# A change to a kernel

A Trainium2 kernel in raw Bass. Each change is traced through the code before it is run; then its result is given, and at the end why.

## The inputs

From the reference program:

~~~python
kernel_name = 'mk_metaformer_d1_conv_nchw2048_r4_ada68d'
_drawn_inputs = setup_inputs
def setup_inputs(seed: int=0):
    np.random.seed(seed)
    _w = jnp.asarray
    def _rec_inputs():
        import jax
        import jax.numpy as jnp
        _gk = jax.random.key(seed)
        x = -7.109e-05 + 0.9999 * jax.random.normal(jax.random.fold_in(_gk, 1), (8, 512, 16, 16), jnp.float32)
        return x
    x = _rec_inputs()
    def _L0_conv_setup():
        import jax, jax.numpy as jnp
        import numpy as np
        BN_EPS = 1e-05
        key = jax.random.key(seed)
        k1, k2 = jax.random.split(key)
        B, C, H, W = (8, 512, 16, 16)
        x = jax.random.normal(k1, (B, C, H, W), dtype=jnp.float32)
        cfc_w = jax.random.normal(k2, (C, 3), dtype=jnp.float32) * 0.1
        bn_w = jnp.ones((C,), dtype=jnp.float32)
        bn_b = jnp.zeros((C,), dtype=jnp.float32)
        return {'x': x, 'cfc_w': cfc_w, 'bn_w': bn_w, 'bn_b': bn_b}
    _L0_conv_all = _L0_conv_setup()
    _L0_conv_in = {k: v for k, v in _L0_conv_all.items() if k in ('cfc_w', 'bn_w', 'bn_b')}
    del _L0_conv_all
    def _L0_ffn_setup():
        import jax, jax.numpy as jnp
        import numpy as np
        def _glu(x, wg, wu, wd):
            return jax.nn.silu(x @ wg) * (x @ wu) @ wd
        key = jax.random.key(seed)
        ks = jax.random.split(key, 8)
        B, S, H, I, E = (4, 512, 512, 512, 8)
        s = 0.02
        return {'hidden_states': jax.random.normal(ks[0], (B, S, H), jnp.float32), 'router_w': jax.random.normal(ks[1], (E, H), jnp.float32) * s, 'w1': jax.random.normal(ks[2], (E, H, I), jnp.float32) * s, 'v1': jax.random.normal(ks[3], (E, H, I), jnp.float32) * s, 'w2': jax.random.normal(ks[4], (E, I, H), jnp.float32) * s, 'shared_gate': jax.random.normal(ks[5], (I, H), jnp.float32) * s, 'shared_up': jax.random.normal(ks[6], (I, H), jnp.float32) * s, 'shared_down': jax.random.normal(ks[7], (H, I), jnp.float32) * s}
    _L0_ffn_all = _L0_ffn_setup()
    _L0_ffn_in = {k: v for k, v in _L0_ffn_all.items() if k in ('router_w', 'w1', 'v1', 'w2', 'shared_gate', 'shared_up', 'shared_down')}
    del _L0_ffn_all
    return {'x': x, 'L0_conv_cfc_w': _L0_conv_in['cfc_w'], 'L0_conv_bn_w': _L0_conv_in['bn_w'], 'L0_conv_bn_b': _L0_conv_in['bn_b'], 'L0_ffn_router_w': _L0_ffn_in['router_w'], 'L0_ffn_w1': _L0_ffn_in['w1'], 'L0_ffn_v1': _L0_ffn_in['v1'], 'L0_ffn_w2': _L0_ffn_in['w2'], 'L0_ffn_shared_gate': _L0_ffn_in['shared_gate'], 'L0_ffn_shared_up': _L0_ffn_in['shared_up'], 'L0_ffn_shared_down': _L0_ffn_in['shared_down']}
def setup_inputs(seed=0):
    import zlib
    import numpy as np
    out = dict(_drawn_inputs(seed))
    spreads = {'L0_conv_bn_w': (1.0, 0.6), 'L0_conv_bn_b': (0.0, 0.522)}
    factors = {'L0_ffn_router_w': 2.829, 'L0_ffn_w1': 2.685}
    for name, (base, spread) in spreads.items():
        noise = np.random.default_rng([zlib.crc32(name.encode()), seed]).standard_normal(out[name].shape)
        drawn = base * np.exp(spread * noise) if base else spread * noise
        out[name] = jnp.asarray(drawn.astype(out[name].dtype))
    for name, factor in factors.items():
        out[name] = (out[name] * factor).astype(out[name].dtype)
    return out
~~~

## The kernel

This version passes the check below. Parts that the changes do not touch are left out, as marked.

~~~python
from contextlib import ExitStack
import concourse.bass as bass
from concourse import mybir
F32 = mybir.dt.float32
F32R = mybir.dt.float32r
BF16 = mybir.dt.bfloat16
I32 = mybir.dt.int32
U32 = mybir.dt.uint32
ALU = mybir.AluOpType
ACT = mybir.ActivationFunctionType
AX_X = mybir.AxisListType.X
ds = bass.ds
P = 128
# ... lines 14 to 16 left out
BIG = 2.0 ** 100
MEAN, STD, MAX = range(3)
GATE, UP, DOWN = range(3)
HI, LO = range(2)
RING = 4
SEARCH_FROM, SEARCH_TO = -24.0, 24.0
# ... lines 23 to 28 stand in the diff
FLAG_COL, COLS = 12, 16
def program(nc, B, x_tok, conv_par, router, weights, xn_d, z_d, out):
    T, C = x_tok.shape
    TPB = T // B
    NT = T // P
    KC = C // P
    E = router.shape[1] // KC
# ... lines 36 to 44 stand in the diff
        def ps(name, shape, dt=F32):
            return ctx.enter_context(nc.psum_tensor(name, shape, dt))
        def sem(name):
            return ctx.enter_context(nc.semaphore(name))
        x_sb = sb("x_sb", [P, NT, C])
        w_parts = sb("w_parts", [P, 2, 3, 2, KC, C], F32R)
        w_raw = sb("w_raw", [P, 3, KC, C])
        xT = sb("xT", [P, RING, 2, KC, P], F32R)
        tiles = sb("tiles", [P, RING, C])
        hidden = sb("hidden", [P, 2, C])
        hT = sb("hT", [P, 2, 2, KC, P], F32R)
        diag = sb("diag", [P, 2, C], F32R)
        scratch = sb("scratch", [P, 2176])
        xg = tiles
        zg = x_sb[:, 0:RING, :]
        ident = sb("ident", [P, P])
        ones = sb("ones", [P, P])
# ... lines 62 to 69 stand in the diff
        pidx = sb("pidx", [P, 2])
        tile_start = sb("tile_start", [P, NT])
# ... lines 72 to 79 stand in the diff
        bn_parts = sb("bn_parts", [P, 4, 6])
        tok_mv = sb("tok_mv", [P, NT, 2])
        tok_rstd = sb("tok_rstd", [P, NT])
        tok_shift = sb("tok_shift", [P, NT])
# ... lines 84 to 98 stand in the diff
        slotinfo = sb("slotinfo", [P, 3, NB])
        tokidx = sb("tokidx", [P, NB], U32)
        scatidx = sb("scatidx", [P, NB], U32)
        rtmp = tiles[:, :, :].rearrange("p a c -> p (a c)")
        tab = scratch[0:1, 1024:1024 + (NB + 1) * COLS].bitcast(I32).rearrange("p (b c) -> p b c", c=COLS)
        GU = ps("GU", [P, 4, C])
        th = ps("th", [P, C])
        tx = ps("tx", [P, C])
        yb = ps("yb", [P, C])
        mb = ps("mb", [P, C])
        x_in = [sem(f"x_in{b}") for b in range(B)]
        conv_in = sem("conv_in")
        router_in = sem("router_in")
        w_in = [sem(f"w_in{k}") for k in range(3)]
        whi = sem("whi")
        wlo = sem("wlo")
        dve_own = sem("dve_own")
        pool_own = sem("pool_own")
        iotas = sem("iotas")
        consts = sem("consts")
# ... lines 119 to 121 left out
        aT_ready = sem("aT_ready")
        bank_measured = sem("bank_measured")
# ... lines 124 to 139 stand in the diff
        diag_ready = sem("diag_ready")
        gates_spread = sem("gates_spread")
# ... lines 142 to 150 left out
        xn_out = [sem(f"xn_out{u}") for u in range(RING)]
        tx_done = sem("tx_done")
# ... lines 153 to 175 left out
        slots_ready = sem("slots_ready")
        tables = sem("tables")
        RANKS, COUNTS = slice(0, NT * E), slice(NT * E, NT * E + E)
        SLOTS = slice(COUNTS.stop, COUNTS.stop + FIELDS * NB)
        block = ctx.enter_context(nc.Block())
        def gu(parity, which):
            return GU[:, 2 * parity + which, :]
        def wset(q, k, part, kc):
# ... lines 184 to 189 stand in the diff
            return buf[:, ds(t, 1), :].rearrange("p a c -> p (a c)")
        def chosen_flat():
            at = 2 * NT * E + 2 * NT
            return rtmp[:, at:at + NT * E // 2].bitcast(BF16)
# ... lines 194 to 220 left out
        def _(sp):
            def load_w(q, k):
                src = weights[q, k] if isinstance(q, int) else weights[ds(q, 1), k, :, :].rearrange("a p n -> (a p) n")
                sp.dma_start(w_raw[:, k, :, :].rearrange("p k c -> p (k c)"), src).then_inc(w_in[k], 16)
            xv = x_tok.rearrange("(b t p) c -> b p t c", p=P, t=2)
            for b in range(B):
                sp.dma_start(x_sb[:, 2 * b:2 * b + 2, :], xv[b]).then_inc(x_in[b], 16)
            sp.dma_start(conv[:, :], conv_par).then_inc(conv_in, 16)
            sp.dma_start(router_w[:, :, :], router.rearrange("p (k e) -> p k e", k=KC)).then_inc(router_in, 16)
            for k in range(3):
                load_w(0, k)
            for k in range(3):
                sp.wait_ge(wlo, k + 1)
                load_w(1, k)
            def store_xn(t, u):
                sp.wait_ge(xn_ready, t + 1)
                sp.dma_start(xn_d[ds(t * P, P), :], tiles[:, u, :]).then_inc(xn_out[u], 16)
            def store_z(t):
                sp.wait_ge(y_used, t + 1)
# ... lines 240 to 246 stand in the diff
            for k in range(3):
                if k == DOWN:
                    for t in range(NT - RING, NT - 1):
                        store_z(t)
                sp.wait_ge(wlo, 3 + k + 1)
                load_w(2, k)
            store_z(NT - 1)
            with sp.Fori(3, NSETS) as q:
                for k in range(3):
                    sp.wait_ge(wlo, q * 3 + (k - 2))
                    load_w(q, k)
        @block.gpsimd
        def _(pool):
            n_own = [0]
            def own(ins):
                n_own[0] += 1
                ins.then_inc(pool_own, 1)
                pool.wait_ge(pool_own, n_own[0])
            pool.iota(iota_i[:, :], pattern=[[1, P]], base=0, channel_multiplier=0).then_inc(iotas, 1)
            pool.iota(pidx_i[:, :], pattern=[[0, 2]], base=0, channel_multiplier=1).then_inc(iotas, 1)
            pool.memset(powers[:, 0, :], -0.5).then_inc(consts, 1)
            pool.memset(powers[:, 1, :], 0.5).then_inc(consts, 1)
            pool.memset(powers[:, 2, :], -1.0).then_inc(consts, 1)
# ... lines 270 to 293 stand in the diff
                r, m = tok_rstd[:, 2 * b:2 * b + 2], tok_shift[:, 2 * b:2 * b + 2]
                pool.tensor_scalar(m, tok_mv[:, 2 * b:2 * b + 2, 0], -1.0, None, ALU.mult).then_inc(pool_own, 1)
                n_own[0] += 1
                own(pool.tensor_scalar(r, tok_mv[:, 2 * b:2 * b + 2, 1], LN_C_EPS, None, ALU.add))
                own(pool.tensor_tensor(r, r, powers[:, 0, 0:2], ALU.pow))
                pool.tensor_tensor(m, m, r, ALU.mult).then_inc(rstd_a, 1)
            def channel_std(b):
                pool.wait_ge(squares, 2 * (b + 1))
                own(pool.tensor_scalar(z[:, b, 2:4], z[:, b, 2:4], 1.0 / (TPB - 1), None, ALU.mult))
                pool.wait_ge(bank_measured, 2 * b + 1)
                own(pool.tensor_scalar(z[:, b, 0:2], stats[:, b, 0:2, STD], float(TPB) / (TPB - 1), None, ALU.mult))
                pool.tensor_tensor(stats[:, b, :, STD], z[:, b, :], powers[:, 1, 0:KC], ALU.pow).then_inc(std_done, 1)
            for b in range(B):
                token_rstd(b)
                if b >= 2:
                    channel_std(b - 2)
# ... lines 310 to 320 stand in the diff
                if not (isinstance(b, int) and b == 0):
                    pool.wait_ge(gates_spread, b * 2 + (part - 1))
                src = parts[:, b, :] if isinstance(b, int) else parts[:, ds(b, 1), :].rearrange("p a k -> p (a k)")
                pool.tensor_tensor(diag[:, part, :].rearrange("p (k c) -> p k c", k=KC),
                                   ident[:, :].unsqueeze(1).to_broadcast([P, KC, P]),
                                   src.unsqueeze(2).to_broadcast([P, KC, P]), ALU.mult).then_inc(diag_ready, 1)
            def rstd_tile(t, u):
                pool.wait_ge(stats_b, t + 1)
                r = x1_rstd[:, u:u + 1]
                pool.tensor_tensor(r, x1_mv[:, u, 1:2], eps[:, 0:1], ALU.add).then_inc(x1_eps, 1)
# ... lines 331 to 335 left out
            spread_diag(1, HI)
            spread_diag(1, LO)
            rstd_tile(0, 0)
            rstd_tile(1, 1)
            spread_diag(2, HI)
# ... lines 341 to 347 stand in the diff
                        for part in (HI, LO):
                            spread_diag(j * 2 + (3 + u // 2), part)
            split_lo(1, GATE)
# ... lines 351 to 368 left out
            for u in range(RING):
                pool.wait_ge(xn_out[u], 16 * (NT // RING))
            pool.wait_ge(tx_done, NT)
# ... lines 372 to 380 left out
            def fetch_x(b):
                pool.wait_ge(tx_done, NT + b - RING + 1)
# ... lines 383 to 406 left out
        def _(act):
            def split_hi(raw, hi):
                act.activation(hi, raw, ACT.Copy).then_inc(whi, 1)
            act.wait_ge(consts, N_CONSTS)
            act.activation(warm[:, 0:1], eps[:, 0:1], ACT.Sigmoid).then_inc(warmed, 1)
            def token_norm(b):
# ... lines 413 to 415 left out
                for t in (2 * b, 2 * b + 1):
                    act.activation(tiles[:, t % RING, :], x_sb[:, t, :], ACT.Identity, bias=tok_shift[:, t:t + 1],
                                   scale=tok_rstd[:, t:t + 1]).then_inc(a_ready, 1)
            def channel_squares(b):
                aT = GU[:, 2 * (b % 2) + 1, :].rearrange("p (k t) -> p k t", t=TPB)
                junk = scratch[:, P:P + 8 * TPB].rearrange("p (a i k t) -> p a i k t", a=2, i=2, k=2)
# ... lines 422 to 424 left out
                for k in range(2):
                    act.activation(junk[:, b % 2, 0, k, :], aT[:, k, :], ACT.Copy, scale=-1.0 / TPB,
                                   accum_out=neg_mean[:, b, k:k + 1]).then_inc(means, 1)
                act.wait_ge(means, 2 * (b + 1))
                for k in range(2):
                    act.activation(junk[:, b % 2, 1, k, :], aT[:, k, :], ACT.Square, bias=neg_mean[:, b, k:k + 1],
                                   accum_out=z[:, b, 2 + k:3 + k]).then_inc(squares, 1)
            token_norm(0)
            token_norm(1)
            for b in range(B):
# ... lines 435 to 465 stand in the diff
                act.wait_ge(tx_done, n + 1)
                act.activation(xT[:, slot, HI, :, :], tx[:, :].rearrange("p (k t) -> p k t", k=KC), ACT.Copy).then_inc(xhi, 1)
            def silu_gate(n, parity):
                act.wait_ge(g_done, n + 1)
                act.activation(hidden[:, parity, :], gu(parity, GATE), ACT.Silu).then_inc(silu, 1)
            def h_hi(n, parity):
                act.wait_ge(th_done, n + 1)
                act.activation(hT[:, parity, HI, :, :], th[:, :].rearrange("p (k t) -> p k t", k=KC), ACT.Copy).then_inc(hhi, 1)
            norm_a(0, 0)
            norm_a(1, 1)
            norm_a(2, 2)
            norm_a(3, 3)
            act.activation(warm[:, 1:2], eps[:, 0:1], ACT.Silu).then_inc(warmed, 1)
            x_hi(0, 0)
            x_hi(1, 1)
# ... lines 481 to 493 stand in the diff
            x_hi(NT, 0)
            h_hi(NT - 1, 1)
            silu_gate(NT, 0)
            x_hi(NT + 1, 1)
            for k in (GATE, UP):
                act.wait_ge(w_in[k], 16 * 3)
                act.wait_ge(u_done, NT)
                split_hi(w_raw[:, k, :, :], w_parts[:, 0, k, HI, :, :])
            def next_set(entries):
                other, first, loaded, _, *due = entries
                for k in range(3):
                    with act.If(due[k] > 0):
                        act.wait_ge(w_in[k], loaded)
                        act.wait_ge(y_done if k == DOWN else u_done, first + NT)
                        split_hi(w_raw[:, k, :, :], w_parts[:, ds(other, 1), k, HI, :, :].rearrange("p a k c -> p (a k) c"))
            def step(b, u, j, base):
# ... lines 510 to 514 left out
            def last(b, u, j, base):
# ... lines 516 to 520 left out
        def _(dve):
            n_own = [0]
            def note(ins):
                n_own[0] += 1
                ins.then_inc(dve_own, 1)
            def settle():
                dve.wait_ge(dve_own, n_own[0])
            def own(ins):
                note(ins)
                settle()
            dve.wait_ge(iotas, 2)
            dve.tensor_scalar(pidx_i[:, 1:2], pidx_i[:, 1:2], TPART - 1, None, ALU.bitwise_and).then_inc(dve_own, 1)
            n_own[0] += 1
            own(dve.tensor_copy(iota_f[:, :], iota_i[:, :]))
            own(dve.tensor_copy(pidx[:, :], pidx_i[:, :]))
# ... lines 536 to 547 stand in the diff
                    dve.wait_ge(x_in[tokens], 16)
                    for h in range(2):
                        note(dve.bn_stats(bn_parts[:, h, :], x_sb[:, 2 * tokens + h, :]))
                if channels is not None:
                    aT = GU[:, 2 * (channels % 2):2 * (channels % 2) + 2, :].rearrange("p a (h t) -> p a h t", t=TPB)
# ... lines 553 to 560 left out
                if channels is not None:
                    for k in range(2):
                        note(dve.bn_aggr(stats[:, channels, k, 0:2], bn_parts[:, 2 + k, :]))
                    dve.tensor_reduce(stats[:, channels, 0:2, MAX], aT[:, 0, :, :], AX_X, ALU.max).then_inc(bank_measured, 1)
                    dve.wait_ge(squares, 2 * (channels + 1))
                    dve.tensor_reduce(stats[:, channels, 2:4, MAX], aT[:, 1, :, :], AX_X, ALU.max).then_inc(bank_measured, 1)
                settle()
            for b in range(B + 2):
                measure(b if b < B else None, b - 2 if b >= 2 else None)
            dve.wait_ge(consts, N_CONSTS)
            note(dve.tensor_copy(ones_r[:, :], ones[:, :]))
# ... lines 572 to 621 stand in the diff
            own(dve.tensor_tensor(stats_tmp[:, :, :], stats_f, cw, ALU.mult))
            own(dve.tensor_reduce(z[:, :, :], stats_tmp[:, :, :].rearrange("p b (k s) -> p b k s", s=3), AX_X, ALU.add))
            bnw = conv[:, 3 * KC:4 * KC].unsqueeze(1).to_broadcast([P, B, KC])
            bnb = conv[:, 4 * KC:5 * KC].unsqueeze(1).to_broadcast([P, B, KC])
            own(dve.scalar_tensor_tensor(out=z[:, :, :], in0=z[:, :, :], scalar=-1.0 / (1.0 + BN_EPS) ** 0.5, in1=bnw, op0=ALU.mult, op1=ALU.mult))
            dve.tensor_tensor(z[:, :, :], z[:, :, :], bnb, ALU.subtract).then_inc(z_ready, 1)
            def gate_tile(t, u, batch):
# ... lines 629 to 631 left out
                dve.tensor_tensor(buf, buf, mb[:, :], ALU.mult).then_inc(gate_used, 1)
                dve.wait_ge(gate_used, t + 1)
                dve.tensor_tensor(xt, xt, buf, ALU.add).then_inc(x1_ready, 1)
# ... lines 635 to 640 left out
            def norm_tile(t, u):
                dve.wait_ge(rstd_b, t + 1)
                dve.tensor_scalar(tiles[:, u, :], tile_of(x_sb, t), x1_mv[:, u, 0:1], x1_rstd[:, u:u + 1], ALU.subtract, ALU.mult).then_inc(xn_ready, 1)
            def x_lo(n, slot):
                dve.wait_ge(xhi, n + 1)
                dve.tensor_tensor(xT[:, slot, LO, :, :], tx[:, :].rearrange("p (k t) -> p k t", k=KC),
                                  xT[:, slot, HI, :, :].bitcast(F32), ALU.subtract).then_inc(xlo, 1)
            def keep_logits(t, u):
                dve.wait_ge(logits, t + 1)
                dve.tensor_copy(logit_parts[:, t, :] if isinstance(t, int) else tile_of(logit_parts, t), th[:, 0:2 * E]).then_inc(logits_used, 1)
            def h_lo(n, parity):
                dve.wait_ge(hhi, n + 1)
                dve.tensor_tensor(hT[:, parity, LO, :, :], th[:, :].rearrange("p (k t) -> p k t", k=KC),
                                  hT[:, parity, HI, :, :].bitcast(F32), ALU.subtract).then_inc(hlo, 1)
            def gated(n, parity):
                dve.wait_ge(silu, n + 1)
                dve.wait_ge(u_done, n + 1)
                dve.tensor_tensor(hidden[:, parity, :], hidden[:, parity, :], gu(parity, UP), ALU.mult).then_inc(hid_ready, 1)
            def add_shared(t):
                dve.wait_ge(y_done, t + 1)
                xt = tile_of(x_sb, t)
                dve.tensor_tensor(xt, xt, yb[:, :], ALU.add).then_inc(y_used, 1)
# ... lines 663 to 674 left out
            keep_logits(1, 1)
            x_lo(3, 3)
# ... lines 677 to 683 stand in the diff
                    gate_tile(t, u, j * 2 + (2 + u // 2))
                    norm_tile(t, u)
# ... lines 686 to 690 left out
            def carve(space, at, *widths):
                cuts = [at + sum(widths[:i]) for i in range(len(widths) + 1)]
                return [space[:, i:j] for i, j in zip(cuts, cuts[1:])]
            def by_tile(v):
                return v.rearrange("p (t e) -> p t e", e=E)
# ... lines 696 to 702 stand in the diff
            field = field.bitcast(BF16).rearrange("p (t f) -> p t f", f=FIELDS)
            blk = blk.bitcast(BF16).rearrange("p (t b) -> p t b", b=NB)
            inblk, sel = slot_matrices()
            sel = sel.rearrange("p t (f b) -> p t f b", f=FIELDS)
            inT = [P, NT, E]
            def choose():
                dve.wait_ge(logits_used, NT)
                for u in range(RING):
                    dve.wait_ge(xn_out[u], 16 * (NT // RING))
                own(dve.tensor_tensor(L, logit_parts[:, :, 0:E], logit_parts[:, :, E:2 * E], ALU.add))
                own(dve.tensor_reduce(mx, L, AX_X, ALU.max))
                dve.tensor_scalar(route_w[:, :], mx, -1.0, None, ALU.mult).then_inc(w_ready, 1)
# ... lines 715 to 718 left out
                dve.tensor_tensor(chosen, best.unsqueeze(2).to_broadcast(inT), rev, ALU.is_equal).then_inc(chosen_ready, 1)
            def place():
# ... lines 721 to 735 left out
                dve.tensor_tensor(inblk, iota_f[:, :].unsqueeze(1).to_broadcast([P, NT, P]),
                                  slot_bj[:, 1, :].unsqueeze(2).to_broadcast([P, NT, P]), ALU.is_equal).then_inc(sel_ready, 1)
# ... lines 738 to 752 left out
            def slot_tables():
# ... lines 754 to 764 left out
                dve.tensor_tensor(wgt, wgt, S[:, 3, :], ALU.add).then_inc(slots_ready, 1)
# ... lines 766 to 781 left out
            def block_table():
# ... lines 783 to 802 left out
                note(dve.tensor_copy(tab[0:1, 0:NB, 0:TOTAL_COL + 1], ft[:, :, 0:TOTAL_COL + 1]))
                own(dve.tensor_copy(tab[0:1, 0:NB, OTHER_COL:FLAG_COL + 3], ft[:, :, OTHER_COL:FLAG_COL + 3]))
                dve.engine_nop().then_inc(tables, 1)
            def next_set(entries, ks):
# ... lines 807 to 813 stand in the diff
            def add_routed(n, b, u, count):
                dve.wait_ge(y_done, n + 1)
                dve.wait_ge(zg_in[u], count)
                dve.scalar_tensor_tensor(out=zg[:, u, :], in0=yb[:, :], scalar=slotinfo[:, 2, ds(b, 1)], in1=zg[:, u, :],
                                         op0=ALU.mult, op1=ALU.add).then_inc(y_used, 1)
# ... lines 819 to 839 left out
            def step(b, u, j, base):
# ... lines 841 to 847 left out
            def last(b, u, j, base):
# ... lines 849 to 854 left out
        def _(pe):
            pe.wait_ge(consts, N_CONSTS)
            for b in range(B):
                if b >= 2:
                    pe.wait_ge(bank_measured, 2 * (b - 1))
                    pe.wait_ge(squares, 2 * (b - 1))
                aT = GU[:, 2 * (b % 2):2 * (b % 2) + 2, :].rearrange("p a (h t) -> p (a h) t", t=TPB)
                for h in range(2):
                    t = 2 * b + h
                    pe.wait_ge(a_ready, t + 1)
# ... lines 865 to 882 stand in the diff
                for part in (HI, LO):
                    pe.wait_ge(diag_ready, b * 2 + (1 + part))
                    mm = pe.matmul(mb[:, :], ones_r[:, :], diag[:, part, :], start=(part == HI), stop=(part == LO))
                    mm.then_inc(gates_spread, 1)
            def transpose_x(n, src):
                if not (isinstance(n, int) and n == 0):
                    pe.wait_ge(xlo, n)
                for k in range(KC):
                    last = pe.transpose(tx[:, k * P:(k + 1) * P], src[:, k * P:(k + 1) * P], ident[:, :])
                last.then_inc(tx_done, 1)
            def transpose_h(n, parity):
                pe.wait_ge(hid_ready, n + 1)
                for k in range(KC):
                    last = pe.transpose(th[:, k * P:(k + 1) * P], hidden[:, parity, k * P:(k + 1) * P], ident[:, :])
                last.then_inc(th_done, 1)
            def product(dst, left, q, k):
                i = 0
                for kc in range(KC):
                    for lp, wp in ((HI, HI), (HI, LO), (LO, HI)):
                        last = pe.matmul(dst, left[:, lp, kc, :], wset(q, k, wp, kc), start=(i == 0), stop=(i == 3 * KC - 1))
                        i += 1
                return last
            def gate_product(n, slot, parity, q, before):
                pe.wait_ge(wlo, before + 1)
                pe.wait_ge(xlo, n + 1)
                product(gu(parity, GATE), xT[:, slot], q, GATE).then_inc(g_done, 1)
            def up_product(n, slot, parity, q, before):
                pe.wait_ge(wlo, before + 2)
                product(gu(parity, UP), xT[:, slot], q, UP).then_inc(u_done, 1)
            def down_product(n, parity, q, before):
                pe.wait_ge(wlo, before + 3)
                pe.wait_ge(hlo, n + 1)
                product(yb[:, :], hT[:, parity], q, DOWN).then_inc(y_done, 1)
            def route(t, slot):
# ... lines 917 to 919 left out
                for kc in range(KC):
                    for lp in (HI, LO):
                        last = pe.matmul(th[:, 0:2 * E], xT[:, slot, lp, kc, :], router_parts[:, kc, :, :].rearrange("p h e -> p (h e)"),
                                         start=(kc == 0 and lp == HI), stop=(kc == KC - 1 and lp == LO))
                last.then_inc(logits, 1)
# ... lines 925 to 936 left out
            prepare(3)
            up_product(0, 0, 0, 0, 0)
# ... lines 939 to 945 stand in the diff
                    pe.wait_ge(logits_used, n + RING)
                    transpose_h(n, u % 2)
                    up_product(n + 1, (u + 1) % RING, (u + 1) % 2, 0, 0)
                    pe.wait_ge(xn_ready, n + RING + 1)
                    transpose_x(n + RING, tiles[:, u, :])
# ... lines 951 to 954 left out
            def rank():
# ... lines 956 to 962 left out
                for i in range(NT):
                    last = pe.matmul(mb[:, COUNTS], ones_bf[:, :], oh[:, i * E:(i + 1) * E], start=(i == 0), stop=(i == NT - 1))
                last.then_inc(rank_done, 1)
            def fill_slots():
                inblk, sel = slot_matrices()
                pe.wait_ge(sel_ready, 1 + FIELDS)
                for i in range(NT):
                    last = pe.matmul(mb[:, SLOTS], inblk[:, i, :], sel[:, i, :], start=(i == 0), stop=(i == NT - 1))
                last.then_inc(slots_done, 1)
# ... lines 972 to 995 left out
            def step(b, u, j, base):
                n = b + NT
                ahead = (u + 2) % RING
# ... lines 999 to 1005 left out
            def last(b, u, j, base):
# ... lines 1007 to 1011 left out
def kernel(x, L0_conv_cfc_w, L0_conv_bn_w, L0_conv_bn_b, L0_ffn_router_w, L0_ffn_w1, L0_ffn_v1, L0_ffn_w2,
# ... lines 1013 to 1017 left out
    batch, chans, height, width = x.shape
    kc = chans // P
# ... lines 1020 to 1031 left out
    ins = [nc.dram_tensor(n, a.shape, F32, kind="ExternalInput").ap() for n, a in arrays.items()]
# ... lines 1033 to 1039 left out
~~~

## The check

Each version is built for the chip and then run in the instruction-level simulator with its race detector on. The run must end, and the outputs must be finite and agree with the reference within bounds. A version can fail by a data race, a semaphore race, a deadlock, NaN or inf, wrong values, a read of memory that it has not written, or a refusal by the build. The simulator fills memory that was never written with NaN and refuses most reads of bytes that still belong to an earlier tile.

## Change 1, to the kernel above

~~~diff
--- before.py
+++ after.py
@@ -23,6 +23,9 @@
 SEARCH_STEPS = 7
 N_CONSTS = 13
 FIELDS = 6
+TPART = 16
+BY_ACT = 768
+BY_COPY = 8
 SLOT_COL, READY_COL, SLOT2_COL, READY2_COL = range(4)
 TOTAL_COL = 4
 OTHER_COL, FIRST_COL, LOADED_COL, BEFORE_COL = range(8, 12)
@@ -36,9 +39,8 @@
     NSETS = weights.shape[0]
     NB = -(-(NT + E - 1) // RING) * RING
     NV = 3 * C
-    TPART = P // B
     SURE = (NT - 1) // RING * RING
-    assert C == 512 and KC == 4 and TPB == 2 * P and NSETS == E + 1 and E == 8
+    assert TPART * B == P and C == 512 and KC == 4 and TPB == 2 * P and NSETS == E + 1 and E == 8
     with ExitStack() as ctx:
         def sb(name, shape, dt=F32):
             return ctx.enter_context(nc.sbuf_tensor(name, shape, dt))
@@ -62,8 +64,8 @@
         ones_r = sb("ones_r", [P, P], F32R)
         ones_bf = sb("ones_bf", [P, P], BF16)
         upper = sb("upper", [P, P], BF16)
-        same_batch = sb("same_batch", [P, B, TPART])
-        batch_pick = sb("batch_pick", [P, B])
+        same_batch = sb("same_batch", [P, B, TPART], BF16)
+        others = hidden[:, 0, 0:P].rearrange("p (b r) -> p b r", b=B)
         iota_f = sb("iota_f", [P, P])
         iota_i = scratch[:, 0:P].bitcast(I32)
         pidx_i = sb("pidx_i", [P, 2], I32)
@@ -72,8 +74,7 @@
         rev8 = sb("rev8", [P, E])
         powers = sb("powers", [P, 4, B * KC])
         eps = sb("eps", [P, 1])
-        room = sb("room", [P, 1])
-        steps = sb("steps", [P, 2, SEARCH_STEPS])
+        steps = sb("steps", [P, SEARCH_STEPS])
         conv = sb("conv", [P, KC * 5])
         router_w = sb("router_w", [P, KC, E])
         router_parts = sb("router_parts", [P, KC, 2, E], F32R)
@@ -84,15 +85,17 @@
         x1_mv = sb("x1_mv", [P, RING, 2])
         x1_rstd = sb("x1_rstd", [P, RING])
         neg_mean = sb("neg_mean", [P, B, KC // 2])
-        stats = sb("stats", [P, B, KC, 3])
-        count_junk = xT[:, :, :, :, :].rearrange("p r i k t -> p (r i k t)")[:, 0:NV]
+        stats_rows = sb("stats_rows", [P, B, TPART])
+        stats_f = stats_rows[:, :, 0:KC * 3]
+        stats = stats_f.rearrange("p b (k s) -> p b k s", s=3)
         stats_tmp = tiles[:, 3, 0:B * KC * 3].rearrange("p (b s) -> p b s", b=B)
         z = sb("z", [P, B, KC])
         gates_hi = sb("gates_hi", [P, B + 1, KC], F32R)
         gates = sb("gates", [P, B + 1, KC])
         search = sb("search", [P, 16])
-        sign_sum = sb("sign_sum", [P, 2])
-        med_diag = sb("med_diag", [P, B])
+        sign_sum = sb("sign_sum", [P, 1])
+        counts_bf = sb("counts_bf", [P, 2], BF16)
+        slice_junk = hidden[:, 1, 0:2 * P].rearrange("p (a c) -> p a c", a=2)
         warm = sb("warm", [P, 2])
         logit_parts = sb("logit_parts", [P, NT, 2 * E])
         route_w = sb("route_w", [P, NT])
@@ -124,16 +127,20 @@
         means = sem("means")
         squares = sem("squares")
         std_done = sem("std_done")
+        means_kept = sem("means_kept")
         spread_ready = sem("spread_ready")
+        spread_act = sem("spread_act")
         v_ready = sem("v_ready")
         thr_ready = sem("thr_ready")
-        pen_ready = sem("pen_ready")
-        v1_counted = sem("v1_counted")
         sign_summed = sem("sign_summed")
-        signs = sem("signs")
         below = sem("below")
         n_below = sem("n_below")
-        med_diag_ready = sem("med_diag_ready")
+        least_ready = sem("least_ready")
+        least_spread = sem("least_spread")
+        v1_counted = sem("v1_counted")
+        n_upto_v1 = sem("n_upto_v1")
+        median_ready = sem("median_ready")
+        whi_first = sem("whi_first")
         medians_ready = sem("medians_ready")
         z_ready = sem("z_ready")
         g_ready = sem("g_ready")
@@ -184,6 +191,10 @@
             if isinstance(q, int):
                 return w_parts[:, q, k, part, kc, :]
             return w_parts[:, ds(q, 1), k, part, kc, :].rearrange("p a c -> p (a c)")
+        def stats_columns(of, to):
+            return stats_rows[:, :, of:to].rearrange("p b s -> p s b").unsqueeze(3).to_broadcast([P, to - of, B, TPART])
+        def spread_rows(of, to):
+            return scratch[:, of * P:to * P].rearrange("p (s b r) -> p s b r", s=to - of, b=B)
         def tile_of(buf, t):
             if isinstance(t, int):
                 return buf[:, t, :]
@@ -240,7 +251,7 @@
                 sp.dma_start(z_d[ds(t * P, P), :], tile_of(x_sb, t)).then_inc(z_out, 16)
             for t in range(RING):
                 store_xn(t, t)
-            with sp.Fori(0, NT // RING - 1) as j:
+            for j in range(NT // RING - 1):
                 for u in range(RING):
                     store_xn(j * RING + (RING + u), u)
                     store_z(j * RING + u)
@@ -270,24 +281,25 @@
             pool.memset(powers[:, 3, :], 2.718281828459045).then_inc(consts, 1)
             pool.memset(eps[:, :], LN_T_EPS).then_inc(consts, 1)
             pool.memset(ones[:, :], 1.0).then_inc(consts, 1)
-            pool.memset(room[:, :], NV // 2 - 0.5 - C / 2).then_inc(consts, 1)
+            pool.memset(stats_rows[:, :, KC * 3:TPART], BIG).then_inc(consts, 1)
             pool.memset(ones_bf[:, :], 1.0).then_inc(consts, 1)
             pool.memset(gates[:, B, :], 0.0).then_inc(consts, 1)
             pool.memset(ident[:, :], 0.0).then_inc(pool_own, 1)
-            pool.memset(batch_pick[:, :], 0.0).then_inc(pool_own, 1)
+            pool.memset(others[:, :, :], 0.0).then_inc(pool_own, 1)
             pool.memset(same_batch[:, :, :], 1.0).then_inc(pool_own, 1)
             n_own[0] = 3
             own(pool.memset(upper[:, :], 1.0))
             pool.affine_select(out=ident[:, :], in_=ident[:, :], compare_op=ALU.not_equal, fill=1.0, base=0,
                                pattern=[[-1, P]], channel_multiplier=1).then_inc(consts, 1)
-            pool.affine_select(out=batch_pick[:, :], in_=batch_pick[:, :], compare_op=ALU.not_equal, fill=1.0, base=0,
-                               pattern=[[-TPART, B]], channel_multiplier=1).then_inc(consts, 1)
             pool.affine_select(out=upper[:, :], in_=upper[:, :], compare_op=ALU.is_gt, fill=0.0, base=0,
                                pattern=[[1, P]], channel_multiplier=-1).then_inc(consts, 1)
-            own(pool.affine_select(out=same_batch[:, :, :], in_=same_batch[:, :, :], compare_op=ALU.is_ge, fill=0.0, base=0,
-                                   pattern=[[-TPART, B], [0, TPART]], channel_multiplier=1))
-            pool.affine_select(out=same_batch[:, :, :], in_=same_batch[:, :, :], compare_op=ALU.is_ge, fill=0.0,
-                               base=TPART - 1, pattern=[[TPART, B], [0, TPART]], channel_multiplier=-1).then_inc(consts, 1)
+            def in_batch(compare, fill, base, step, tile):
+                return pool.affine_select(out=tile[:, :, :], in_=tile[:, :, :], compare_op=compare, fill=fill, base=base,
+                                          pattern=[[step, B], [0, TPART]], channel_multiplier=-1 if step > 0 else 1)
+            own(in_batch(ALU.is_ge, 0.0, 0, -TPART, same_batch))
+            in_batch(ALU.is_ge, 0.0, TPART - 1, TPART, same_batch).then_inc(consts, 1)
+            own(in_batch(ALU.is_ge, BIG, 0, -TPART, others))
+            in_batch(ALU.is_ge, BIG, TPART - 1, TPART, others).then_inc(consts, 1)
             pool.wait_ge(consts, N_CONSTS)
             def token_rstd(b):
                 pool.wait_ge(stats_a, b + 1)
@@ -310,11 +322,15 @@
             channel_std(B - 2)
             channel_std(B - 1)
             def split_lo(q, k):
-                pool.wait_ge(whi, 3 * q + k + 1)
+                pool.wait_ge(whi, 3 * (q - 1) + k + 1)
                 pool.tensor_tensor(w_parts[:, q % 2, k, LO, :, :], w_raw[:, k, :, :], w_parts[:, q % 2, k, HI, :, :].bitcast(F32),
                                    ALU.subtract).then_inc(wlo, 1)
             for k in range(3):
-                split_lo(0, k)
+                for kc in range(KC):
+                    pool.wait_ge(whi_first, k * KC + kc + 1)
+                    low = pool.tensor_tensor(w_parts[:, 0, k, LO, kc, :], w_raw[:, k, kc, :],
+                                             w_parts[:, 0, k, HI, kc, :].bitcast(F32), ALU.subtract)
+                low.then_inc(wlo, 1)
             pool.wait_ge(g_ready, 2)
             def spread_diag(b, part):
                 parts = gates_hi[:, :, :].bitcast(F32) if part == HI else gates
@@ -341,7 +357,7 @@
             spread_diag(2, LO)
             rstd_tile(2, 2)
             rstd_tile(3, 3)
-            with pool.Fori(0, NT // RING - 1) as j:
+            for j in range(NT // RING - 1):
                 for u in range(RING):
                     rstd_tile(j * RING + (RING + u), u)
                     if u % 2 == 1:
@@ -435,31 +451,34 @@
                 channel_squares(b)
                 if b + 2 < B:
                     token_norm(b + 2)
-            def first_hi(q, k):
-                act.wait_ge(w_in[k], 16 * (q + 1))
-                split_hi(w_raw[:, k, :, :], w_parts[:, q, k, HI, :, :])
+            def first_hi(c):
+                k, kc = divmod(c, KC)
+                if kc == 0:
+                    act.wait_ge(w_in[k], 16)
+                act.activation(w_parts[:, 0, k, HI, kc, :], w_raw[:, k, kc, :], ACT.Copy).then_inc(whi_first, 1)
+            act.wait_ge(means_kept, 1)
+            act.wait_ge(std_done, B)
+            act.wait_ge(bank_measured, 2 * B)
+            act.activation(spread_rows(BY_COPY, KC * 3), stats_columns(BY_COPY, KC * 3), ACT.Copy).then_inc(spread_act, 1)
+            sign_junk = scratch[:, P:P + BY_ACT]
+            V_act = GU[:, :, :].rearrange("p a c -> p (a c)")[:, 2 * C:2 * C + BY_ACT]
+            act.wait_ge(v_ready, 1)
             for i in range(SEARCH_STEPS):
                 act.wait_ge(thr_ready, i + 1)
-                act.activation(tiles[:, 3, :], GU[:, 2, :], ACT.Sign, bias=search[:, 3:4], scale=-1.0,
+                act.activation(sign_junk, V_act, ACT.Sign, bias=search[:, 3:4], scale=-1.0,
                                accum_out=sign_sum[:, 0:1]).then_inc(sign_summed, 1)
-                act.wait_ge(sign_summed, i + 1)
-                act.activation(sign_sum[:, 1:2], sign_sum[:, 0:1], ACT.Identity, bias=room[:, 0:1], scale=-0.5).then_inc(signs, 1)
-                if i < 3:
-                    first_hi(0, i)
-            for k in range(2):
-                first_hi(1, k)
-            act.wait_ge(pen_ready, 2)
-            act.activation(count_junk, scratch[:, 0:NV], ACT.Copy, scale=1.0 / BIG, accum_out=search[:, 5:6]).then_inc(v1_counted, 1)
-            first_hi(1, DOWN)
+                first_hi(i)
+            for c in range(SEARCH_STEPS, 3 * KC):
+                first_hi(c)
             act.wait_ge(z_ready, 1)
             act.activation(gates[:, 0:B, :], z[:, :, :], ACT.Sigmoid, scale=-1.0).then_inc(g_ready, 1)
             act.wait_ge(g_ready, 1)
             act.activation(gates_hi[:, :, :], gates[:, :, :], ACT.Copy).then_inc(g_ready, 1)
             def norm_a(t, u):
                 act.wait_ge(z_ready, 1)
-                if not isinstance(t, int):
-                    act.wait_ge(xn_out[u], (t - u) * 4)
-                    act.wait_ge(tx_done, t - 3)
+                if t >= RING:
+                    act.wait_ge(xn_out[u], 16 * (t // RING))
+                    act.wait_ge(tx_done, t - RING + 1)
                 bias, scale = (v[:, t:t + 1] if isinstance(t, int) else v[:, ds(t, 1)] for v in (tok_shift, tok_rstd))
                 act.activation(tiles[:, u, :], tile_of(x_sb, t), ACT.Identity, bias=bias, scale=scale).then_inc(a_again, 1)
             def x_hi(n, slot):
@@ -481,13 +500,16 @@
             x_hi(2, 2)
             silu_gate(0, 0)
             x_hi(3, 3)
-            with act.Fori(0, NT // RING - 1) as j:
-                for u in range(RING):
-                    n = j * RING + u
-                    norm_a(n + RING, u)
-                    h_hi(n, u % 2)
-                    silu_gate(n + 1, (u + 1) % 2)
-                    x_hi(n + RING, u)
+            for n in range(NT - RING):
+                u = n % RING
+                norm_a(n + RING, u)
+                h_hi(n, u % 2)
+                silu_gate(n + 1, (u + 1) % 2)
+                x_hi(n + RING, u)
+                if n in (2, 4, 6):
+                    k = n // 2 - 1
+                    act.wait_ge(w_in[k], 16 * 2)
+                    split_hi(w_raw[:, k, :, :], w_parts[:, 1, k, HI, :, :])
             for n in range(NT - RING, NT - 1):
                 h_hi(n, n % 2)
                 silu_gate(n + 1, (n + 1) % 2)
@@ -536,12 +558,9 @@
             dve.tensor_scalar(tile_start[:, :], iota_f[:, 0:NT], float(P), None, ALU.mult).then_inc(dve_own, 1)
             dve.tensor_scalar(rev8[:, :], iota_f[:, 0:E], -1.0, float(E), ALU.mult, ALU.add).then_inc(dve_own, 1)
             n_own[0] += 2
-            width = SEARCH_TO - SEARCH_FROM
-            for i in range(SEARCH_STEPS):
-                step = width / (TPART + 1) ** (i + 1)
-                dve.memset(steps[:, 0, i:i + 1], step).then_inc(dve_own, 1)
-                dve.tensor_scalar(steps[:, 1, i:i + 1], pidx[:, 1:2], 1.0, step, ALU.add, ALU.mult).then_inc(dve_own, 1)
-                n_own[0] += 2
+            step_of = [(SEARCH_TO - SEARCH_FROM) / (TPART + 1) ** (i + 1) for i in range(SEARCH_STEPS)]
+            for i, step in enumerate(step_of):
+                note(dve.tensor_scalar(steps[:, i:i + 1], pidx[:, 1:2], 1.0, step, ALU.add, ALU.mult))
             own(dve.memset(search[:, 0:1], SEARCH_FROM))
             def measure(tokens, channels):
                 if tokens is not None:
@@ -572,50 +591,54 @@
             dve.wait_ge(router_in, 16)
             own(dve.tensor_copy(router_parts[:, :, HI, :], router_w[:, :, :]))
             dve.tensor_tensor(router_parts[:, :, LO, :], router_w[:, :, :], router_parts[:, :, HI, :].bitcast(F32), ALU.subtract).then_inc(router_ready, 1)
-            spread_in = scratch[:, 0:NV].rearrange("p (s b r) -> p s b r", s=KC * 3, b=B)
             dve.wait_ge(means, 2 * B)
-            own(dve.tensor_scalar(stats[:, :, 2:4, MEAN], neg_mean[:, :, :], -1.0, None, ALU.mult))
-            dve.wait_ge(bank_measured, 2 * B)
+            dve.tensor_scalar(stats[:, :, 2:4, MEAN], neg_mean[:, :, :], -1.0, None, ALU.mult).then_inc(means_kept, 1)
             dve.wait_ge(std_done, B)
-            stats_f = stats[:, :, :, :].rearrange("p b k s -> p b (k s)")
-            dve.tensor_copy(spread_in, stats_f.rearrange("p b s -> p s b").unsqueeze(3).to_broadcast([P, KC * 3, B, TPART])).then_inc(spread_ready, 1)
-            V = GU[:, 0:3, :].rearrange("p a c -> p (a c)")
+            dve.wait_ge(means_kept, 1)
+            dve.tensor_copy(spread_rows(0, BY_COPY), stats_columns(0, BY_COPY)).then_inc(spread_ready, 1)
+            low, cnt, thr, v1, m2, cand, ahead = (search[:, i:i + 1] for i in (0, 1, 3, 4, 6, 7, 8))
+            by_dve = NV - BY_ACT
+            V = GU[:, :, :].rearrange("p a c -> p (a c)")
+            V_dve, slices = V[:, 0:by_dve], V[:, by_dve:by_dve + P]
+            junk = tiles[:, 0:3, :].rearrange("p a c -> p (a c)")[:, 0:by_dve]
+            dve.tensor_scalar(thr, low, steps[:, 0:1], None, ALU.add).then_inc(thr_ready, 1)
             dve.wait_ge(v_ready, 1)
-            low, cnt, ind, thr, v1, c1, m2, cand, ahead = (search[:, i:i + 1] for i in range(9))
-            junk = tiles[:, 0:3, :].rearrange("p a c -> p (a c)")
-            V2 = GU[:, 0:2, :].rearrange("p a c -> p (a c)")
-            junk2 = tiles[:, 0:2, :].rearrange("p a c -> p (a c)")
-            dve.tensor_tensor(thr, low, steps[:, 1, 0:1], ALU.add).then_inc(thr_ready, 1)
             dve.wait_ge(thr_ready, 1)
             for i in range(SEARCH_STEPS):
-                own(dve.tensor_scalar(junk2, V2, thr, 0.0, ALU.is_le, ALU.add, accum_out=cnt))
+                own(dve.tensor_scalar(junk, V_dve, thr, float((BY_ACT + 1 - NV) / 2), ALU.is_le, ALU.add, accum_out=cnt))
+                dve.wait_ge(sign_summed, i + 1)
+                dve.tensor_scalar(counts_bf[:, 0:1], cnt, -2.0, sign_sum[:, 0:1], ALU.mult, ALU.is_gt).then_inc(below, 1)
+                if i:
+                    own(dve.scalar_tensor_tensor(out=low, in0=yb[:, i - 1:i], scalar=step_of[i - 1], in1=low, op0=ALU.mult, op1=ALU.add))
                 if i + 1 < SEARCH_STEPS:
-                    note(dve.tensor_tensor(ahead, low, steps[:, 1, i + 1:i + 2], ALU.add))
-                dve.wait_ge(signs, i + 1)
-                dve.tensor_tensor(ind, cnt, sign_sum[:, 1:2], ALU.is_lt).then_inc(below, 1)
-                settle()
-                dve.wait_ge(n_below, i + 1)
-                if i + 1 < SEARCH_STEPS:
-                    dve.scalar_tensor_tensor(out=thr, in0=yb[:, 0:1], scalar=steps[:, 0, i:i + 1], in1=ahead, op0=ALU.mult,
+                    own(dve.tensor_scalar(ahead, low, steps[:, i + 1:i + 2], None, ALU.add))
+                    dve.wait_ge(n_below, i + 1)
+                    dve.scalar_tensor_tensor(out=thr, in0=yb[:, i:i + 1], scalar=step_of[i], in1=ahead, op0=ALU.mult,
                                              op1=ALU.add).then_inc(thr_ready, 1)
                     dve.wait_ge(thr_ready, i + 2)
-                own(dve.scalar_tensor_tensor(out=low, in0=yb[:, 0:1], scalar=steps[:, 0, i:i + 1], in1=low, op0=ALU.mult, op1=ALU.add))
-            pen = scratch[:, 0:NV]
-            def least(outside, bound, least):
-                dve.tensor_scalar(pen, V, bound, BIG, outside, ALU.mult).then_inc(pen_ready, 1)
-                dve.wait_ge(pen_ready, 1 if bound is low else 2)
-                own(dve.tensor_tensor_reduce(junk, V, pen, 1.0, 3e38, ALU.add, ALU.min, least))
-            least(ALU.is_lt, low, v1)
-            least(ALU.is_le, v1, m2)
+            dve.wait_ge(n_below, SEARCH_STEPS)
+            own(dve.scalar_tensor_tensor(out=low, in0=yb[:, SEARCH_STEPS - 1:SEARCH_STEPS], scalar=step_of[-1], in1=low,
+                                         op0=ALU.mult, op1=ALU.add))
+            pen, folded = slice_junk[:, 0, :], slice_junk[:, 1, :]
+            others_f = hidden[:, 0, 0:P]
+            def least_of_batch(n, least, mine):
+                dve.tensor_tensor_reduce(folded, slices, pen, 1.0, 3e38, ALU.add, ALU.min, mine).then_inc(least_ready, 1)
+                dve.wait_ge(least_spread, n)
+                own(dve.tensor_tensor_reduce(folded, tx[:, (n - 1) * P:n * P], others_f, 1.0, 3e38, ALU.add, ALU.min, least))
+            own(dve.tensor_scalar(pen, slices, low, BIG, ALU.is_lt, ALU.mult))
+            least_of_batch(1, v1, search[:, 9:10])
+            dve.tensor_scalar(pen, slices, v1, 0.0, ALU.is_le, ALU.add, accum_out=counts_bf[:, 1:2]).then_inc(v1_counted, 1)
             dve.wait_ge(v1_counted, 1)
-            own(dve.tensor_scalar(cand, c1, NV // 2 + 0.5, BIG, ALU.is_lt, ALU.mult))
-            own(dve.tensor_tensor(cand, cand, v1, ALU.add))
-            own(dve.tensor_tensor(m2, m2, cand, ALU.min))
-            own(dve.tensor_tensor(m2, m2, v1, ALU.add))
-            dve.tensor_scalar(med_diag[:, :], batch_pick[:, :], m2, 0.5, ALU.mult, ALU.mult).then_inc(med_diag_ready, 1)
+            own(dve.tensor_scalar(pen, pen, BIG, None, ALU.mult))
+            least_of_batch(2, m2, search[:, 10:11])
+            dve.wait_ge(n_upto_v1, 1)
+            own(dve.tensor_scalar(cand, yb[:, 8:9], NV // 2 + 0.5, BIG, ALU.is_lt, ALU.mult))
+            own(dve.tensor_scalar(cand, cand, v1, m2, ALU.add, ALU.min))
+            dve.tensor_scalar(cand, cand, v1, 0.5, ALU.add, ALU.mult).then_inc(median_ready, 1)
             dve.wait_ge(medians_ready, 1)
             cw = conv[:, 0:KC * 3].unsqueeze(1).to_broadcast([P, B, KC * 3])
-            own(dve.tensor_tensor(stats_tmp[:, :, :], stats_f, yb[:, 8:8 + B].unsqueeze(2).to_broadcast([P, B, KC * 3]), ALU.subtract))
+            medians = tx[:, 2 * P:3 * P].rearrange("p (b r) -> p b r", b=B)[:, :, 0:1]
+            own(dve.tensor_tensor(stats_tmp[:, :, :], stats_f, medians.to_broadcast([P, B, KC * 3]), ALU.subtract))
             own(dve.tensor_tensor(stats_f, stats_tmp[:, :, :], stats_tmp[:, :, :], ALU.mult))
             own(dve.tensor_tensor(stats_f, stats_f, stats_tmp[:, :, :], ALU.mult))
             dve.wait_ge(conv_in, 16)
@@ -677,7 +700,7 @@
             gated(0, 0)
             keep_logits(2, 2)
             keep_logits(3, 3)
-            with dve.Fori(0, NT // RING - 1) as j:
+            for j in range(NT // RING - 1):
                 for u in range(RING):
                     n = j * RING + u
                     t = n + RING
@@ -696,7 +719,7 @@
             TE = NT * E
             L, score, mx, best, chosen, rank, first_slot, cmp, slot, slot_i, slot_bj, field, wrest, blk = carve(
                 rtmp, 0, TE, TE, NT, NT, TE // 2, TE, E, TE, NT, 2 * NT, 2 * NT, NT * FIELDS // 2, NT, NT * NB // 2)
-            nblk, end, first = carve(stats[:, :, :, :].rearrange("p b k s -> p (b k s)"), 0, E, E, E)
+            nblk, end, first = carve(stats_rows[:, :, :].rearrange("p b r -> p (b r)"), 0, E, E, E)
             L, score, rank, chosen = (by_tile(v) for v in (L, score, rank, chosen.bitcast(BF16)))
             cmp = cmp.rearrange("p (e t) -> p e t", e=E)
             slot_i, slot_bj = (v.rearrange("p (a t) -> p a t", a=2) for v in (slot_i.bitcast(I32), slot_bj))
@@ -807,7 +830,7 @@
                 other, _, _, before, *due = entries
                 for k in ks:
                     with dve.If(due[k] > 0):
-                        dve.wait_ge(whi, before + (k + 4))
+                        dve.wait_ge(whi, before + (k + 1))
                         dve.wait_ge(wlo, before + (k + 3))
                         lo, hi = (w_parts[:, ds(other, 1), k, part, :, :].rearrange("p a k c -> p (a k) c") for part in (LO, HI))
                         dve.tensor_tensor(lo, w_raw[:, k, :, :], hi.bitcast(F32), ALU.subtract).then_inc(wlo, 1)
@@ -865,18 +888,32 @@
                     for k in range(KC):
                         last = pe.transpose(aT[:, k, h * P:(h + 1) * P], tiles[:, t % RING, k * P:(k + 1) * P], ident[:, :])
                 last.then_inc(aT_ready, 1)
-            spread_in = scratch[:, 0:NV].rearrange("p (s r) -> p s r", s=KC * 3)
-            pe.wait_ge(spread_ready, 1)
+            pe.wait_ge(means_kept, 1)
+            pe.wait_ge(std_done, B)
             pe.wait_ge(bank_measured, 2 * B)
-            V = GU[:, 0:3, :].rearrange("p a c -> p (a c)")
+            V = GU[:, :, :].rearrange("p a c -> p (a c)")
             for s in range(KC * 3):
-                last = pe.transpose(V[:, s * P:(s + 1) * P], spread_in[:, s, :], ident[:, :])
-            last.then_inc(v_ready, 1)
+                at = s * P if s * P < NV - BY_ACT else 2 * C + s * P - (NV - BY_ACT)
+                if s == 0:
+                    pe.wait_ge(spread_ready, 1)
+                if s == BY_COPY:
+                    pe.wait_ge(spread_act, 1)
+                pe.transpose(V[:, at:at + P], scratch[:, s * P:(s + 1) * P], ident[:, :])
+            pe.transpose(V[:, NV - BY_ACT:NV - BY_ACT + P], stats_rows[:, :, :].rearrange("p b r -> p (b r)"), ident[:, :]).then_inc(v_ready, 1)
+            mates = same_batch[:, :, :].rearrange("p b r -> p (b r)")
             for i in range(SEARCH_STEPS):
                 pe.wait_ge(below, i + 1)
-                pe.matmul(yb[:, 0:1], same_batch[:, :, :].rearrange("p b r -> p (b r)"), search[:, 2:3], start=True, stop=True).then_inc(n_below, 1)
-            pe.wait_ge(med_diag_ready, 1)
-            pe.matmul(yb[:, 8:8 + B], ones[:, :], med_diag[:, :], start=True, stop=True).then_inc(medians_ready, 1)
+                pe.matmul(yb[:, i:i + 1], mates, counts_bf[:, 0:1], start=True, stop=True).then_inc(n_below, 1)
+            def to_all(to, column):
+                return pe.transpose(tx[:, to * P:(to + 1) * P], search[:, column:column + 1].to_broadcast([P, P]), ident[:, :])
+            pe.wait_ge(least_ready, 1)
+            to_all(0, 9).then_inc(least_spread, 1)
+            pe.wait_ge(v1_counted, 1)
+            pe.matmul(yb[:, 8:9], mates, counts_bf[:, 1:2], start=True, stop=True).then_inc(n_upto_v1, 1)
+            pe.wait_ge(least_ready, 2)
+            to_all(1, 10).then_inc(least_spread, 1)
+            pe.wait_ge(median_ready, 1)
+            to_all(2, 7).then_inc(medians_ready, 1)
             def spread_gate(b):
                 if not (isinstance(b, int) and b == 0):
                     pe.wait_ge(gate_used, 2 * b if isinstance(b, int) else b * 2)
@@ -939,7 +976,7 @@
             route(2, 2)
             spread_gate(2)
             route(3, 3)
-            with pe.Fori(0, NT // RING - 1) as j:
+            for j in range(NT // RING - 1):
                 for u in range(RING):
                     n = j * RING + u
                     gate_product(n + 1, (u + 1) % RING, (u + 1) % 2, 0, 0)
~~~

### Trace

1. Hunks in order.
- Constants `TPART = 16`, `BY_ACT = 768`, `BY_COPY = 8`; the assert gains `TPART * B == P` (16·8 = 128).
- `same_batch` becomes BF16; `batch_pick` is replaced by `others`, an alias of `hidden[:, 0, 0:P]`.
- `room` goes; `steps` becomes [P, 7].
- `stats_rows` [P, 8, 16] holds `stats` in columns 0:12; new `counts_bf`, `slice_junk` = `hidden[:, 1, 0:256]`.
- New semaphores `means_kept`, `spread_act`, `least_ready`, `least_spread`, `n_upto_v1`, `median_ready`, `whi_first`; `pen_ready`, `signs`, `med_diag_ready` go.
- Helpers `stats_columns`, `spread_rows` (scratch).
- `Fori` loops on SP, POOL, ACT, DVE, PE become Python loops.
- POOL constants; `split_lo` count shifted by 3; set 0 split per `kc`.
- ACT: half of the spread copy, Sign over `V_act`, set 1 split moved into the tile loop.
- DVE: new search and median; `nblk` carved from `stats_rows`; `whi` wait `k + 1`.
- PE: new `V` layout, a 13th transpose, BF16 matmuls into `yb`, `to_all` into `tx`.

2. Does `consts` still reach 13? powers 4, eps 1, ones 1, stats_rows pad 1, ones_bf 1, gates 1, ident 1, upper 1, same_batch 1, others 1: 13. `n_own[0] = 3` matches three memsets (ident, others, same_batch); `own(memset upper)` waits for 4, so all four precede the selects. `others` keeps 0 where p − 16b ≥ 0 and 15 + 16b − p ≥ 0, BIG elsewhere. The pad is ordered before PE by `pe.wait_ge(consts, N_CONSTS)`.

3. `whi` and `wlo` counts. Set 0 now raises `whi_first` 12 times (7 in the search, c = 7..11 after); POOL waits `k*KC + kc + 1` ≤ 12 and raises `wlo` on the last `kc`, giving 1, 2, 3. The four subtractions touch disjoint `kc` slices. Set 1 raises `whi` to 1, 2, 3 at n = 2, 4, 6; `split_lo(1, k)` waits k + 1. Every later `whi` value is 3 lower, and DVE's `k + 4` becomes `k + 1`. `w_in[k]` reaches 32 after `wlo` ≥ k + 1, which needs only `whi_first`. The other `split_lo(1, ·)` calls are left out; the printed one follows POOL's tile loop, which does not wait on `whi`, so no cycle appears.

4. Who used scratch before the new spread writes? `channel_squares` junk is `scratch[:, 128:2176]`. ACT's copy writes 1024:1536 after `std_done` ≥ 8. `channel_std(7)` raises that only after `squares` ≥ 16, so the Square junk writes are complete; the Copy junk writes complete by ACT's own `means` wait. DVE's copy writes 0:1024 after the same `std_done`, and `iota_i` in 0:128 was read under `own`. These are closed.

5. Are the stats complete for both copies? Means of channels 2:4: `means_kept`, waited on by ACT, DVE, PE. STD: `std_done`. MAX: ACT and PE wait `bank_measured` ≥ 16. DVE's `dve.wait_ge(bank_measured, 2 * B)` is removed, yet `stats_columns(0, 8)` reads columns 2 and 5, the MAX of channels 0:2, written by `tensor_reduce(...).then_inc(bank_measured, 1)`, which is not noted. For batch 7 that reduce makes `bank_measured` 15, and `channel_std(7)` waits `2 * b + 1` = 15 before raising `std_done` to 8. DVE waits `std_done` ≥ 8. The second reduce writes columns 8 and 11, outside 0:8, inside ACT's range. The chain through POOL closes it.

6. Layout of `V`. by_dve = 768. s = 0..5 go to 0:768 (banks 0, 1), s = 6..11 to 1024 + 128s − 768 = 1024..1792 (banks 2, 3), slices to 768:896 (bank 1). DVE reads banks 0–1 only, ACT banks 2–3 only, so the rule of the Trainium skill, PSUM — Partial Sum Buffer, that two engines must not touch one bank and quadrant together, holds. Earlier readers of `GU` are covered by `bank_measured` ≥ 16 and, for ACT, `std_done`. `v_ready` rides on the last transpose; that page states matmuls complete in program order.

7. `sign_junk = scratch[:, 128:896]` overwrites transposed sources; `act.wait_ge(v_ready, 1)` precedes it. Sign i + 1 against Sign i: `thr_ready` i + 2 follows DVE's `sign_summed` wait.

8. Search loop. i = 0: count, wait `sign_summed` 1, write `counts_bf[:, 0:1]`, `below` 1; PE writes `yb[:, 0]`, `n_below` 1; `thr` rewritten, `thr_ready` 2. Overwrites of `cnt`, `sign_sum`, `thr` and `counts_bf` all follow `n_below`, which follows `below`.
i = 1: after `then_inc(below, 1)` makes 2, PE is free to issue `pe.matmul(yb[:, 1:2], ...)`. DVE's next instruction is `own(dve.scalar_tensor_tensor(out=low, in0=yb[:, i - 1:i], ...))`, reading `yb[:, 0:1]`. Is the read ordered against that matmul? PE waits only `below` ≥ 2, raised by the instruction before the read. DVE's `n_below` wait for 2 comes two instructions after the read. Its earlier wait, `n_below` ≥ 1, covers matmul 0 only. `yb` is [128, 512] fp32, 2 KiB a partition, one bank, and both cover all four quadrants. Neither side waits for the other.

9. Does the different column save it? The same PSUM page says a different address in the same bank and quadrant still collides, and that guarding goes by bank. In the passing code both `yb` reads stood after `dve.wait_ge(n_below, i + 1)` and before the next `below`. The deferred `low` update sits exactly in the window of the PE write. The pair recurs for i = 2..6 (i = 6: read column 5, write column 6). This is a PE write and a DVE read of one bank with no order, present in the program on every schedule.

10. Values of the search. cnt = count + (769 − 1536)/2 = count − 383.5; −2·cnt > S with S = 2a − 768 gives count + a < 767.5, the old bound. `n_below` values ≤ 16 and slice counts ≤ 128 are exact in BF16. `low` at trip i uses step i − 1, `thr` = low + (r+1)·step(i+1) + n·step(i). Consistent.

11. Median tail. Slices: partition 16b + r holds statistic r of batch b; pad rows are BIG. `tx` reads follow `least_spread` 1 and 2; the next `to_all` follows `least_ready` 2 or `median_ready`, each raised after the earlier `own` read. `yb[:, 8:9]` is written after `v1_counted` and read after `n_upto_v1`. BIG + BIG = 2^101 stays finite. `folded` is rewritten after `least_spread`, downstream of `least_ready`. Whether a BF16 `accum_out` and a step-0 transpose source are accepted, the Trainium skill does not say; a refusal is possible but not shown.

12. Remaining. `norm_a`: `(t - u) * 4` = 16·(t // 4), `t - 3` = t − RING + 1, unchanged. `hidden` aliases are overwritten by `silu_gate` only after `z_ready`. `carve` takes `stats_rows` flat 0:24, written in lines left out. SBUF growth is small, and PSUM stays at 8 banks.

13. Weighing. The unordered `yb` bank access of steps 8–9 is first met at search trip 1, before the median tail, and follows from printed lines alone. A build refusal would come earlier but rests on unknown builder behaviour. The forecast is a data race, a PSUM bank conflict on `yb`.

Verdict before the run: it fails with a data race (chance of passing: 10 in 100).

### Result

The version failed with a data race.

~~~text
PsumBankConflict: PSUM bank conflict (core 0): PE WRITE(yb) and the earlier DVE READ(yb) both use PSUM bank 6, partitions 0-31, and nothing orders them: the earlier instruction is DVE instruction #114 and engine PE is only synchronized with DVE instructions through #113.
Prior Instruction I-2646 : DVE TensorScalarPtr out=[dt.float32@search_set:[[16, 128], [1, 1]]] in=[dt.float32@yb_set:[[512, 128], [1, 1]], 2.823529411764706, dt.float32@search_set:[[16, 128], [1, 1]]] op0=AluOpType.mult reverse0=False op1=AluOpType.add reverse1=False apply_transpose=False is_tensor_scalar_addr=False is_scalar_tensor_tensor=True is_tensor_tensor_scan=False negate_second_output=False  update:S[dve_own]++1
Current Instruction I-4956 :  PE Matmult wait:S[below]>=2 out=[dt.float32@yb_set+1:[[512, 128], [1, 1]]] in=[dt.bfloat16@counts_bf_set:[[2, 128], [1, 1]], dt.bfloat16@same_batch_set:[[128, 128], [1, 128]]] start_tensor_calc=True stop_tensor_calc=True tile_size=(128, 128) tile_position=(0, 0)  update:S[n_below]++1
~~~

## Trying a fix

Steps 8 and 9 found it: the earlier access is DVE #114, the deferred `low` update at i = 1; the PE write is the matmul waiting only `below>=2`, raised by #113. Both use bank 6. The read of column i - 1 must finish before `below` i + 1.

~~~diff
--- before.py
+++ after.py
@@ -607,8 +607,8 @@
             for i in range(SEARCH_STEPS):
                 own(dve.tensor_scalar(junk, V_dve, thr, float((BY_ACT + 1 - NV) / 2), ALU.is_le, ALU.add, accum_out=cnt))
+                if i:
+                    own(dve.scalar_tensor_tensor(out=low, in0=yb[:, i - 1:i], scalar=step_of[i - 1], in1=low, op0=ALU.mult, op1=ALU.add))
                 dve.wait_ge(sign_summed, i + 1)
                 dve.tensor_scalar(counts_bf[:, 0:1], cnt, -2.0, sign_sum[:, 0:1], ALU.mult, ALU.is_gt).then_inc(below, 1)
-                if i:
-                    own(dve.scalar_tensor_tensor(out=low, in0=yb[:, i - 1:i], scalar=step_of[i - 1], in1=low, op0=ALU.mult, op1=ALU.add))
                 if i + 1 < SEARCH_STEPS:
                     own(dve.tensor_scalar(ahead, low, steps[:, i + 1:i + 2], None, ALU.add))
~~~

The update completes under `own` before `below` releases the next matmul, in every trip from 1 to 6. Column i - 1 is already present, since the previous trip waited `n_below` >= i, and `ahead` still reads the updated `low`. Counts and sizes stay the same. The `thr` and final `low` reads already finish before PE may write `yb` again. The remaining risk is a later fault that the first one hid, in the median tail or the unrolled tile loops. Chance of passing: 82 in 100.

The patched version passed the check.

The run confirms that with the `low` update settled under `own` before `below` rises, no race is reported and the values agree; the patched version was not run on a chip. The patch cures the fault. It gives up the overlap of that update with the matmul of the same trip, while `ahead` keeps its place beside it. A place after `dve.wait_ge(n_below, i + 1)` would also order the read, but `ahead`, which needs the updated `low`, would have to move behind it; that was not tried.

## Why change 1 failed

The deciding rule comes from the Trainium skill, PSUM — Partial Sum Buffer: two engines must be ordered per bank and quadrant, even on disjoint columns. Before the change, both reads of `yb` in a trip stood after `dve.wait_ge(n_below, i + 1)` and finished before the next `below`.

A chip would be harmed whenever the two accesses overlap: that page reports status 1004 and wrong data for colliding reads.

The trace in hindsight. Steps 8 and 9 decided it, and both hold. Two side remarks elsewhere are wrong. Step 1 says that ACT takes half of the spread copy, but `BY_COPY` is 8 of 12 columns, so ACT copies 4 of 12, a third, as step 4's ranges show. Step 12 speaks of SBUF growth, but by the declared shapes the use falls: `same_batch` halves by 256 bytes a partition, while `stats_rows` adds 128 over `stats`. Neither remark bears on the race.

Step 11 left open whether a BF16 `accum_out` and a step-0 transpose source are accepted. The build accepted both, and the patched version keeps them and passes the check.

Step 3's "no cycle appears" and step 12's remark on `carve` rested on left-out lines. The patch leaves those lines alone, and the patched version ends in the simulator. The trace named no second fault, and the run showed none.

To carry over. When a PSUM read is moved past the increment that releases the next matmul, check which bank and quadrants that matmul writes. A new column per trip in the same bank and quadrants does not separate the two engines; a different bank, different quadrants or a wait does.
